# A change to a kernel

A Trainium2 kernel in raw Bass. Each change is traced through the code before it is run; then its result is given, and at the end why.

## The inputs

From the reference program:

~~~python
kernel_name = 'mk_gnn_preln_d1_gnn_r16_1d33c8'
~~~

The reference program's inputs, by name, type and shape:

~~~text
x: float32 [6250, 128]
src: int32 [106250]
dst: int32 [106250]
L0_gnn_W1: float32 [128, 256]
L0_gnn_b1: float32 [256]
L0_gnn_We1: float32 [512, 1]
L0_gnn_be1: float32 [1]
L0_gnn_Wn1: float32 [256, 256]
L0_gnn_bn1: float32 [256]
L0_gnn_We2: float32 [512, 1]
L0_gnn_be2: float32 [1]
L0_gnn_W2: float32 [256, 128]
L0_gnn_b2: float32 [128]
~~~

## The kernel

This version passes the check below. Parts that the changes do not touch are left out, as marked.

~~~python
from contextlib import ExitStack
import concourse.bass as bass
from concourse import mybir
PART = 128
NODES, FEAT = 6250, 128
HID = 2 * FEAT
EDGES = 106250
NODE_TILES = -(-NODES // PART)
LAST_ROWS = NODES - (NODE_TILES - 1) * PART
NODES_PAD = NODE_TILES * PART
EDGE_TILES = -(-EDGES // PART)
UNROLL = 16
LAG = 6
BLOCKS = -(-(EDGE_TILES - 1 + NODE_TILES) // PART)
TABLE = BLOCKS * PART
SPARE = NODE_TILES
PAD_DST = SPARE * PART
GROUP = 7
NODE_TURNS = NODE_TILES // GROUP
# ... lines 20 to 23 left out
FIRST_AHEAD = 8
N_RING = 4
SOURCE, ONE = HID, HID + 1
ROW = HID + 2
ROW1 = FEAT + 2
WIDTH = (FEAT, FEAT + 1, ROW, FEAT)
SOURCES = (None, FEAT + 1, SOURCE)
TAB1_ACT = 2
# ... lines 32 to 34 left out
HALF = 416
HALF_EACH = 4
HALF_PART = HALF // HALF_EACH
HALF_TURNS = HALF // UNROLL
NUMBER = 511
HALF_PAIRS = HALF + NODE_TILES - 1
# ... lines 41 to 43 left out
DENSE_STEPS = GROUPS * NODE_TILES
BLOCK = GROUP_TILES * PART
CHUNK = 7
CHUNKS = 3 * DENSE_STEPS // CHUNK
WINDOW = 8
WINDOWS = DENSE_TILES * PART // WINDOW
CELLS = WINDOW * NODE_TILES
APART = CELLS + WINDOW
SLOTS = HALF + WINDOWS
SLOT_PART = SLOTS // 2
SLOT_COLS = -(-SLOTS // PART)
QUAD = 4
PAIR_QUADS, SLOT_QUADS = HALF_PAIRS // QUAD, SLOTS // QUAD
REGIONS, REGION = 5, 512
FIRST_BANKS = BANKS - REGIONS - 1
C_RING, LM_RING, S_RING = 3, 3, 3
C_TILE = NODE_TILES * PART
FLUSH = PART // WINDOW
FLUSHES = SLOTS // FLUSH
# ... lines 63 to 65 left out
SURE = HALF // FLUSH
PAIRS_FROM, PAIRS_EARLY = 2 * FLUSH, 176
DENSE_FROM = FLUSH * (SURE + 2) + 10
PIECE_LAG, PIECE_SPLIT = 4, 4
LAST_SLOT = DENSE_FROM + FLUSH * (DENSE_TILES - 1) + 2 * PIECES_EACH + PIECE_LAG
TURNS = LAST_SLOT // QUAD + 1
DENSE_BANKS = GROUP_TILES
NARROW = (1, 3)
# ... lines 74 to 79 stand in the diff
GATE_LEAD = W_RING - 1
ADDED = [(HALF_PAIRS + DENSE_TILES) * k for k in (1, 2, 3, 4)]
FAR = 5000.0
def pairs_at(s):
    early = SURE * FLUSH
    if s <= early:
        return max(s - PAIRS_FROM, 0) * PAIRS_EARLY // (early - PAIRS_FROM)
    return min(PAIRS_EARLY + (s - early) * (HALF_PAIRS - PAIRS_EARLY) // (SLOTS - early - FLUSH), HALF_PAIRS)
def piece_slot(t, i):
    return DENSE_FROM + FLUSH * t + 2 * i
# ... lines 90 to 93 left out
LN_EPS, NORM_EPS = 1e-05, 1e-12
def gnn_kernel(nc, x, src, dst, W1, b1, We1, be1, Wn1, bn1, We2, be2, W2, b2,
# ... lines 96 to 103 left out
    with ctx:
# ... lines 105 to 112 left out
        ident = sb("ident", [PART, PART + 1])
        iota = sb("iota", [PART, PART])
        node_no = sb("node_no", [PART, NODE_TILES])
        pair_no = sb("pair_no", [PART, BLOCKS])
        ones = sb("ones", [PART, PART])
        step1 = sb("step1", [PART, G_RING * PART])
        w1e = step1[:, 0:ROW]
        b1e_bc = step1[:, ROW:2 * ROW]
# ... lines 121 to 123 left out
        b1_col = sb("b1_col", [PART, 2])
# ... lines 125 to 136 left out
        slot_cols = sb("slot_cols", [PART, 6, SLOT_COLS])
        slot_i = sb("slot_i", [PART, 3, SLOT_COLS], i32)
        slot_rows = sb("slot_rows", [6 * SLOT_COLS, PART], i32)
        pair_dst = sb("pair_dst", [PART, HALF_PAIRS])
        gate2 = sb("gate2", [PART, 4 * PART])
        w1n, b1n_bc = gate2[:, 0:HID], gate2[:, HID:2 * HID]
# ... lines 143 to 146 left out
        lower = sb("lower", [PART, NODE_TILES])
# ... lines 148 to 156 left out
        tab1 = acc1[:, 0:NODE_TILES, :]
        source3 = sb("source3", [PART, NODE_TILES])
        xn = xbuf[:, 0:NODE_TILES, :]
        stat = sb("stat", [PART, 2, NODE_TILES])
        roots = sb("roots", [PART, 2, NODE_TILES])
        mean = sb("mean", [PART, NODE_TILES])
# ... lines 163 to 170 left out
        credit = sb("credit", [PART, 10])
# ... lines 172 to 174 left out
        def within(whole, at, shape, dt=fp32):
# ... lines 176 to 179 left out
            part = whole[:, at:at + words]
            part = part if dt == fp32 else part.bitcast(dt)
# ... lines 182 to 184 left out
        in_half_tile = within(spare_rows[0:HALF_PART, :], 0, [HALF_EACH, HALF_PAIRS])
        half_src = within(spare_rows[0:HALF_PART, :], HALF_EACH * HALF_PAIRS, [HALF_EACH, PART], i32)
        half_src_f = within(spare_rows[0:HALF_PART, :], HALF_EACH * (HALF_PAIRS + PART), [HALF_EACH, PART])
        dense_rel = within(spare_rows[0:HALF_PART, :], HALF_EACH * (HALF_PAIRS + 2 * PART), [HALF_EACH, PART], i32)
        dense_win = within(spare_rows[0:HALF_PART, :], HALF_EACH * (HALF_PAIRS + 3 * PART), [HALF_EACH, PART], i32)
        first_bc = within(spare_rows, 5 * TABLE, [TABLE])
        squares = within(spare_rows, 6 * TABLE, [NODE_TILES, FEAT])
# ... lines 192 to 207 left out
        last_row = within(spare_sums[0:1, :], (4 * GROUP + 3 * BLOCKS) * PART, [PART])
        first = (within(spare_rows[0:1, :], 6 * TABLE + NODE_TILES * FEAT, [TABLE]),
                 within(between[0:1, :], GROUP * TABLE // 2, [TABLE]))
        w1T, b1_rep = within(gate2[:, :], 0, [2, PART]), within(gate2[:, :], 2 * PART, [2, PART])
# ... lines 212 to 217 left out
        count_to = within(spare_acc[0:1, :], 3 * turn_slots, [1 + turn_slots], i32)
# ... lines 219 to 221 left out
        in_tile = within(spare_acc[0:HALF_PART, :], at_slots, [HALF_EACH, SLOTS])
        at_half = at_slots + HALF_EACH * SLOTS
        slot_no = within(spare_acc, at_half, [SLOTS])
        dense_key = within(spare_acc[0:HALF_PART, :], at_half + SLOTS, [HALF_EACH, PART])
        half_key = within(spare_acc[0:HALF_PART, :], at_half + SLOTS + 4 * PART, [HALF_EACH, PART])
        half_dst = within(spare_acc[0:HALF_PART, :], at_half + SLOTS + 4 * PART, [HALF_EACH, PART], i32)
        at_small = at_half + SLOTS + 8 * PART
        ends_i, half_ends_i = (within(spare_acc[0:HALF_PART, :], at_small + 8 * k, [2, HALF_EACH], i32) for k in range(2))
        ends, half_ends = (within(spare_acc[0:HALF_PART, :], at_small + 16 + 8 * k, [2, HALF_EACH]) for k in range(2))
        dense_off, half_off = (within(spare_acc[0:HALF_PART, :], at_small + 32 + 4 * k, [HALF_EACH]) for k in range(2))
        low_bc = within(spare_acc, at_small + 40, [1])
        spare_w = weights[:, :, :].rearrange("p a b -> p (a b)")
        dense_dst = within(spare_w[0:HALF_PART, :], 0, [HALF_EACH, PART], i32)
        dense_src = within(spare_w[0:HALF_PART, :], 4 * PART, [HALF_EACH, PART], i32)
        dense_lo = within(spare_w[0:HALF_PART, :], 4 * PART, [HALF_EACH, PART])
# ... lines 237 to 245 left out
        lo_col, cell_col = (within(tab_area, at_cols + k * SLOTS, [SLOTS]) for k in range(2))
        cell_no = within(tab_area, at_cols + 2 * SLOTS, [CELLS], f16)
# ... lines 248 to 253 left out
        ps_high = ctx.enter_context(nc.psum_tensor("ps_high", [PART, REGIONS * REGION], fp32))
        ps = [ctx.enter_context(nc.psum_tensor(f"ps{i}", [PART, REGION], fp32)) for i in range(BANKS - REGIONS)] + [
            ps_high[:, REGION * i:REGION * (i + 1)] for i in range(REGIONS)]
        ld_src, ld_first, ld_nodes, ld_const, ld_w = (sem(n) for n in ("ld_src", "ld_first", "ld_nodes", "ld_const", "ld_w"))
        ld_x, ld_x_last, ld_x2 = sem("ld_x"), sem("ld_x_last"), sem("ld_x2")
        const_ready, pads_ready = sem("const_ready"), sem("pads_ready")
# ... lines 260 to 265 left out
        dve_chain = sem("dve_chain")
        first_ready, first_sent, first_moved = (sem(n) for n in ("first_ready", "first_sent", "first_moved"))
        src_ready, setup_block, setup_moved = (sem(n) for n in ("src_ready", "setup_block", "setup_moved"))
        sums_begun, slot_cols_ready, slot_rows_sent = sem("sums_begun"), sem("slot_cols_ready"), sem("slot_rows_sent")
        slot_rows_ready, ld_slot_rows = sem("slot_rows_ready"), sem("ld_slot_rows")
# ... lines 271 to 273 left out
        tile_chain, lower_chain, lower_done = sem("tile_chain"), sem("lower_chain"), sem("lower_done")
        lower_ready, deg_ready, sqrt_need, sqrt_done = sem("lower_ready"), sem("deg_ready"), sem("sqrt_need"), sem("sqrt_done")
        centred, squared = sem("centred"), sem("squared")
        tab_ready, tab_stored = [sem(f"tab_ready{k}") for k in range(2)], [sem(f"tab_stored{k}") for k in range(4)]
        w1T_sent, w1T_ready, b1_rep_ready, w_prod, w_prod_ready = (
            sem(n) for n in ("w1T_sent", "w1T_ready", "b1_rep_ready", "w_prod", "w_prod_ready"))
# ... lines 280 to 292 left out
        scale1_ready, tab1_by_act = sem("scale1_ready"), sem("tab1_by_act")
        half_ready, low_sent, ld_half, ld_half_gather, ld_slots = (sem(n) for n in ("half_ready", "low_sent", "ld_half", "ld_half_gather", "ld_slots"))
        keys_ready, in_tile_ready, lo_ready, cols_sent, cols_taken = (
            sem(n) for n in ("keys_ready", "in_tile_ready", "lo_ready", "cols_sent", "cols_taken"))
        half_tile_ready, half_cols_sent, half_taken, tables_ready, half_rows_ready = (
            sem(n) for n in ("half_tile_ready", "half_cols_sent", "half_taken", "tables_ready", "half_rows_ready"))
# ... lines 299 to 311 left out
        def dense_sum(k, j):
            if k not in NARROW:
                return ps[j][:, 0:WIDTH[k]]
            at = (j - NARROW_BANK.index(NARROW_BANK[j])) * WIDTH[k]
# ... lines 316 to 322 left out
        def quad_loader(engine, *parts):
            loaded = []
            def load(end):
                while len(loaded) * QUAD < min(end, HALF_PAIRS):
                    at = slice(len(loaded) * QUAD, (len(loaded) + 1) * QUAD)
# ... lines 328 to 333 left out
        def load_eight(engine, part, i, top, step=1):
# ... lines 335 to 366 left out
        def _(sp):
# ... lines 368 to 397 left out
            sp.dma_start(dense_dst[:, :, :], dst_s[bass.ds(dense_at, HALF), :].rearrange(by_part, q=HALF_PART)).then_inc(ld_half, 16)
            sp.dma_start(dense_src[:, :, :], src_s[bass.ds(dense_at, HALF), :].rearrange(by_part, q=HALF_PART)).then_inc(ld_half, 16)
            with nc.allow_non_contiguous_dma("first destination of each edge tile"):
                for late in range(2):
                    sp.dma_start(ends_i[:, late, :].unsqueeze(2), dst_s[bass.ds(dense_at + late, HALF), 0:1].rearrange(by_part, q=HALF_PART)).then_inc(ld_half, 16)
                    sp.dma_start(half_ends_i[:, late, :].unsqueeze(2), dst_s[bass.ds(gathered_at + late, HALF), 0:1].rearrange(by_part, q=HALF_PART)).then_inc(ld_half_gather, 16)
            sp.dma_start(half_dst[:, :, :], dst_s[bass.ds(gathered_at, HALF), :].rearrange(by_part, q=HALF_PART)).then_inc(ld_half_gather, 16)
            sp.dma_start(half_src[:, :, :], src_s[bass.ds(gathered_at, HALF), :].rearrange(by_part, q=HALF_PART)).then_inc(ld_src, 16)
            def store(k, tab, lo, n):
                sp.dma_start(node_view(tables[k])[:, lo:lo + n, :], tab[:, lo:lo + n, :]).then_inc(tab_stored[k], 16)
            def store_products(k, tab, phase):
                for lo, n in PIECES:
                    sp.wait_ge(tiles_read, GROUP + NODE_TILES * phase + lo + n)
                    store(k, tab, lo, n)
            def relay_pass(k):
                for i in range(HALF_TURNS):
                    entered = nc.values_load_multi_w_load_instructions(
                        entry_row[0:1, i * UNROLL:(i + 1) * UNROLL], engines=[SYN], min_val=1, max_val=HALF_PAIRS + 1,
                        skip_runtime_bounds_check_because="entries are bounded when they are made")[1]
                    for u in range(UNROLL):
                        sp.wait_ge(landed[u], tiles_before(k) + 16 * (i + 1))
                        sp.sem_inc(tiles_landed[k], 1)
                        sp.wait_ge(pairs_done[k], entered[u] & NUMBER)
# ... lines 421 to 432 stand in the diff
            with nc.allow_non_contiguous_dma("numbers of slots in turns of eight, and of flushes"):
                for part, to in enumerate((cell_to, zero_to)):
                    sp.dma_start(to, slot_row(part).rearrange("c (i u) -> c i u", u=2 * QUAD)).then_inc(ld_slot_rows, 16)
                sp.dma_start(done_from.rearrange("p (c m) -> p c m", c=SLOT_COLS), slot_row(2)).then_inc(ld_slot_rows, 16)
                sp.dma_start(count_to[:, 1:].rearrange("p (c m) -> p c m", c=SLOT_COLS), slot_row(3)).then_inc(ld_slot_rows, 16)
# ... lines 438 to 443 stand in the diff
                if i < NODE_TURNS - 1:
                    sp.wait_ge(pool_scaled, i + 1)
                else:
                    sp.wait_ge(tab_ready[1], i - NODE_TURNS + 2)
                store(1, tabg, lo, n)
            relay_pass(1)
            store_products(2, tab3, 1)
            relay_pass(2)
            for lo, n in PIECES:
                sp.wait_ge(tiles_read, GROUP + NODE_TILES * 2 + lo + n)
                store(3, tab4, lo, n)
# ... lines 455 to 457 left out
            sp.wait_ge(sqrt_need, 2)
# ... lines 459 to 469 left out
        def _(pool):
            nc.gpsimd.memset(xbuf[:, NODE_TILES - 1, :], 0.0).then_inc(pads_ready, 1)
            nc.gpsimd.memset(credit[:, 2:3], 0.0).then_inc(tiles_sent, GROUP)
            nc.gpsimd.memset(credit[:, 3:4], 0.0).then_inc(tiles_done, GROUP)
            nc.gpsimd.memset(credit[:, 4:5], 0.0).then_inc(tiles_read, GROUP)
            nc.gpsimd.memset(credit[:, 5:6], 0.0).then_inc(h_squared, GROUP)
            nc.gpsimd.memset(credit[:, 6:7], 0.0).then_inc(coarse_ready, GROUP)
            nc.gpsimd.memset(credit[:, 7:8], 0.0).then_inc(lb_idx_ready, 2)
            nc.gpsimd.memset(xbuf[:, SPARE, :], 0.0).then_inc(acc_cleared, 1)
            nc.gpsimd.memset(no_cells[:, :], 0.0).then_inc(acc_cleared, 1)
            nc.gpsimd.memset(minus[:, 0, :], -float(APART)).then_inc(acc_cleared, 1)
            nc.gpsimd.memset(minus[:, 1, :], -float(PART)).then_inc(acc_cleared, 1)
# ... lines 482 to 501 left out
            def gather_pass(k):
                pool.wait_ge(tab_stored[k], 16 * (NODE_TURNS if k == 0 else len(PIECES)))
                for t in range(HALF):
                    ahead = min(UNROLL, FIRST_AHEAD + t // 4)
                    if t >= ahead:
                        pool.wait_ge(slots_free, tiles_before(k) + t - ahead + LAG + 1)
# ... lines 508 to 514 left out
            def scale_rows(i):
                t = bass.ds(i * GROUP, GROUP)
                pool.wait_ge(scale_ready, i + 1)
                nc.gpsimd.tensor_tensor(tabg[:, t, 0:FEAT], xbuf[:, t, :],
                                        row_scale[:, t].unsqueeze(2).to_broadcast([PART, GROUP, FEAT]), ALU.mult).then_inc(pool_scaled, 1)
            pool.wait_ge(setup_moved, 1)
            gather_pass(0)
            pool.wait_ge(pairs_added, ADDED[0])
            def clear_turn(i):
                nc.gpsimd.tensor_copy(accg[:, bass.ds(i * GROUP, GROUP), :],
                                      ident[:, PART:PART + 1].unsqueeze(2).to_broadcast([PART, GROUP, ROW1])).then_inc(acc2_cleared, 1)
# ... lines 526 to 537 left out
            with pool.Fori(0, NODE_TURNS) as i:
                for u in range(1, GROUP, 2):
                    pool.wait_ge(tiles_sent, tile_count(2, i, u) + 1)
                    nc.gpsimd.tensor_copy(staged[:, u, :].unsqueeze(1), acc3[:, bass.ds(i * GROUP + u, 1), 0:HID]).then_inc(odd_staged, 1)
            gather_pass(3)
        @block.scalar
        def _(act):
            act.dma_start(order[:, 1, :], by_partition(1)).then_inc(ld_order, 16)
            act.dma_start(node_no[:, :], node_no_in).then_inc(ld_nodes, 16)
            act.dma_start(pair_no[:, :], pair_no_in).then_inc(ld_const, 16)
            act.dma_start(ident[:, 0:PART], ident_in).then_inc(ld_const, 16)
            act.dma_start(iota[:, :], iota_in).then_inc(ld_const, 16)
            act.dma_start(last_row[:, :], last_row_in).then_inc(ld_const, 16)
            act.dma_start(half_no[:, :, :], half_no_in).then_inc(ld_slots, 16)
            act.dma_start(slot_no[:, :], slot_no_in).then_inc(ld_slots, 16)
            act.wait_ge(first_sent, 1)
            for h in range(2):
                act.activation(first_bc[:, h * (TABLE // 2):(h + 1) * (TABLE // 2)], ps[h][:, 0:TABLE // 2], ACT.Copy).then_inc(first_moved, 1)
            act.wait_ge(first_moved, 2)
            act.wait_ge(ld_nodes, 16)
            def sign_sums(k, h):
                act.wait_ge(lb_idx_ready, k + 1)
                for u in range(GROUP):
                    act.wait_ge(coarse_ready, k * GROUP + (u + 1))
                    act.activation(compared[:, u, :], first_bc[:, :], ACT.Sign, bias=node_no[:, bass.ds(k * GROUP + u, 1)], scale=-1.0,
                                   accum_out=coarse[:, h, u:u + 1]).then_inc(coarse_ready, 1)
# ... lines 564 to 567 left out
            act.dma_start(w1e[:, 0:HID], W1).then_inc(ld_w, 16)
            act.dma_start(wn1e[:, :, 0:HID], Wn1.rearrange("(c p) n -> p c n", p=PART)).then_inc(ld_w, 16)
            with nc.allow_non_contiguous_dma("columns of weights and biases"):
                for part, (a, b) in enumerate(((0, HID), (HID, 2 * HID))):
                    act.dma_start(we1[:, :, part], We1[a:b, 0].rearrange("(c p) -> p c", p=PART)).then_inc(ld_w, 16)
                    act.dma_start(wn1e[:, :, HID + part], We2[a:b, 0].rearrange("(c p) -> p c", p=PART)).then_inc(ld_w, 16)
                act.dma_start(b1_col[:, :], b1.rearrange("(c p) -> p c", p=PART)).then_inc(ld_w, 16)
                act.dma_start(bn1_col[:, :], bn1.rearrange("(c p) -> p c", p=PART)).then_inc(ld_w, 16)
            act.dma_start(b1e_bc[:, 0:HID], b1.partition_broadcast(PART)).then_inc(ld_w, 16)
            act.dma_start(w2[:, :, :], W2.rearrange("(c p) n -> p c n", p=PART)).then_inc(ld_w, 16)
# ... lines 578 to 589 stand in the diff
            root(1, roots[:, :, :], stat[:, :, :])
            act.wait_ge(scale1_ready, 1)
            with act.Fori(NODE_TILES - TAB1_ACT * GROUP, NODE_TILES) as j:
                act.activation(tab1[:, bass.ds(j, 1), :].rearrange("p o f -> p (o f)"), xbuf[:, bass.ds(j, 1), :].rearrange("p o f -> p (o f)"),
                               ACT.Relu, scale=row_scale[:, bass.ds(j, 1)]).then_inc(tab1_by_act, 1)
            by_act = NODE_TILES - TAB1_ACT * GROUP
            act.wait_ge(tab_ready[0], NODE_TURNS - TAB1_ACT)
# ... lines 597 to 614 stand in the diff
            def read_tile(t):
                act.wait_ge(flushed, 16 * (t + SURE + 1))
                if t >= C_IN:
                    act.wait_ge(widened, PIECES_EACH * (t - C_IN + 1))
                act.dma_start(c_in[:, t % C_IN, :], counts[1 + t, :, :]).then_inc(count_in_landed, 16)
            def widen(t, i):
                n = PIECES_EACH * t + i
                if i == 0:
                    act.wait_ge(count_in_landed, 16 * (t + 1))
                ins = act.activation(wide[:, n % WIDE_RING, :], c_in[:, t % C_IN, i * PIECE * PART:(i + 1) * PIECE * PART], ACT.Copy)
# ... lines 625 to 670 left out
            def move_turned(i, u):
                act.wait_ge(tiles_sent, tile_count(0, i, u) + (GROUP + 1))
                act.wait_ge(tiles_done, tile_count(0, i, u) + 1)
                act.activation(turned_sb[:, u, 0, :], ps[u % N_RING][:, ROW:ROW + PART], ACT.Copy).then_inc(tiles_turned, 1)
            def square(i, u):
                act.wait_ge(tiles_read, i * GROUP + (GROUP + u + 1))
                act.activation(att[:, bass.ds(i * GROUP + u, 1), :].rearrange("p o f -> p (o f)"), hbuf[:, u, HID:ROW], ACT.Copy)
                act.activation(hbuf[:, u, 0:HID], hbuf[:, u, 0:HID], ACT.Square,
                               accum_out=norm_sq[:, bass.ds(i * GROUP + u, 1)]).then_inc(h_squared, 1)
# ... lines 680 to 711 left out
            def read_counts(c):
                g, part = c * CHUNK % DENSE_STEPS // NODE_TILES, c % (NODE_TILES // CHUNK)
# ... lines 714 to 799 left out
            for j in range(GROUP * (NODE_TURNS - FIN_ACT), NODE_TILES):
                act.activation(acc4[:, j, :], acc4[:, j, :], ACT.Copy, scale=dinv2[:, j:j + 1]).then_inc(fin_scaled, 1)
        @block.tensor
        def _(pe):
            pe.wait_ge(const_ready, 1)
            pe.wait_ge(disorder_ready, 1)
            nc.tensor.matmul(ps[5][0:1, 0:1], disorder, ones[:, 0:1], start=True, stop=True).then_inc(disorder_sent, 1)
            pe.wait_ge(unsorted_ready, 1)
            with pe.If(load_unsorted(TEN) > 0):
                for r in range(2):
                    with pe.Fori(0, EDGE_TILES) as i:
                        pe.wait_ge(sort_hot_ready, i + (2 * EDGE_TILES * r + 1))
                        nc.tensor.matmul(ps[6][:, 0:PART], ones[:, :], sort_hot, start=True, stop=True).then_inc(sort_sent, 1)
# ... lines 813 to 823 left out
            nc.tensor.matmul(ps[6][:, 0:1], ones[0:1, :], half_f[0:1, 1:2], start=True, stop=True).then_inc(low_sent, 1)
# ... lines 825 to 831 left out
            pe.wait_ge(half_tile_ready, 1)
# ... lines 833 to 835 left out
            for k in range(HALF_EACH):
                last = nc.tensor.matmul(ps[6][0:1, 0:HALF_PAIRS], half_no[:, 2, k:k + 1], in_half_tile[:, k, :], start=(k == 0), stop=(k == HALF_EACH - 1))
            last.then_inc(half_cols_sent, 1)
            pe.wait_ge(first_moved, 2)
            pe.wait_ge(lo_ready, 2)
            pe.wait_ge(in_tile_ready, HALF_EACH)
            for c in range(2):
                at = slice(c * SLOT_PART, (c + 1) * SLOT_PART)
                for k in range(HALF_EACH):
                    nc.tensor.matmul(ps[c][:, 0:SLOT_PART], dense_key[:, k, :], in_tile[:, k, at], start=(k == 0), stop=False)
                nc.tensor.matmul(ps[c][:, 0:SLOT_PART], minus[:, 0, :], slot_no[0:1, at], start=False, stop=True).then_inc(cols_sent, 1)
            for c in range(2):
                at = slice(c * SLOT_PART, (c + 1) * SLOT_PART)
# ... lines 849 to 873 stand in the diff
                for at, right in ((0, we1[:, :, :]), (2, wn1e[:, :, 0:HID])):
                    n = right.shape[2]
                    for c in range(2):
# ... lines 877 to 882 stand in the diff
                    if u == 0:
                        first_pass.slots, first_pass.needs = first_pass.slots_next, first_pass.needs_next
                    if m % QUAD == 0:
                        pe.wait_ge(weights_ready, q + 1)
                        pe.wait_ge(tiles_landed[0], first_pass.needs[q % 2] & NUMBER)
                    ins = nc.tensor.matmul(ps[m % FIRST_BANKS][:, 0:FEAT], weights[:, m % (2 * QUAD), :],
                                           rows[:, bass.ds(first_pass.slots[u], 1), 0:FEAT].rearrange("p o f -> p (o f)"), start=True, stop=True)
# ... lines 890 to 892 left out
                    if u == 2 and m + 2 * QUAD < HALF_PAIRS:
# ... lines 894 to 908 left out
                def count(m):
# ... lines 910 to 914 left out
                    wide_clear = CELLS if m < DENSE_FROM else WINDOW
                    ins = nc.tensor.matmul(ps_high[:, bass.ds(first_pass.zero_at[u], wide_clear)], no_cells[:, 0:PART], no_cells[:, 0:wide_clear],
                                           start=True, stop=True, skip_group_check=True)
                    if m >= REGIONS - 2:
                        ins._wait_ge(cells_copied, m - (REGIONS - 2) + 1)
                    nc.tensor.matmul(ps_high[:, bass.ds(first_pass.cell_at[u], CELLS)], lo_hot[b % LM_RING][:, m % QUAD, :], cell_hot[b % LM_RING][:, m % QUAD, :],
                                     start=False, stop=True, skip_group_check=True).then_inc(cells_done, 1)
                    if u == QUAD // 2 and m + 2 * QUAD < SLOTS:
                        first_pass.cells_next = load_turn(2 * (m // (2 * QUAD) + 1))
                    if u == QUAD + QUAD // 2 and m + 2 * QUAD < SLOTS:
                        first_pass.zeros_next = load_turn(2 * (m // (2 * QUAD) + 1) + 1)
# ... lines 926 to 931 stand in the diff
                last.then_inc(cells_cleared, 1)
                pe.wait_ge(ld_slot_rows, 16 * 6)
                first_pass.cells_next, first_pass.zeros_next = load_turn(0), load_turn(1)
                first_pass.slots_next, first_pass.needs_next = load_eight(TEN, 1, 0, UNROLL - 1), load_eight(TEN, 2, 0, HALF, QUAD)
                for s in range(QUAD * TURNS):
                    if s < SLOTS:
                        count(s)
# ... lines 939 to 996 left out
            def turn1(i, u, m):
                pe.wait_ge(tiles_staged, m + 1)
                pe.wait_ge(tiles_read, m + (GROUP + 1 - bank_gap(u)))
                nc.tensor.transpose(ps[u % N_RING][:, ROW:ROW + PART], staged[:, u, 0:FEAT], ident[:, 0:PART]).then_inc(tiles_sent, 1)
            def product1(i, u, m):
                pe.wait_ge(tiles_turned, m + 1)
                nc.tensor.matmul(ps[u % N_RING][:, 0:ROW], turned_sb[:, u, 0, :], w1e[:, :], start=True, stop=True, skip_group_check=True).then_inc(tiles_done, 1)
            def middle_tiles():
# ... lines 1005 to 1009 left out
                def sums_product(j):
# ... lines 1011 to 1014 left out
                    for c in range(2):
                        at = slice(c * PART, (c + 1) * PART)
# ... lines 1017 to 1067 left out
        def _(v):
            steps = [0]
            def chain(ins):
                steps[0] += 1
                ins.then_inc(dve_chain, 1)
                v.wait_ge(dve_chain, steps[0])
# ... lines 1074 to 1078 left out
            nc.vector.scalar_tensor_tensor(within(spare_rows, 0, [TABLE]), order[:, 0, :], 0.0, order[:, 1, :], ALU.add, ALU.is_gt,
                                           accum_out=disorder).then_inc(disorder_ready, 1)
# ... lines 1081 to 1083 left out
            with v.If(load_unsorted(VEC) > 0):
                v.wait_ge(ld_const, 64)
                nc.vector.tensor_scalar(sort_tri, iota[:, :], pair_no[:, 0:1], None, ALU.is_gt).then_inc(sort_added, 1)
                for r in range(2):
# ... lines 1088 to 1106 left out
                    at = round_steps * r + 1 + counting * EDGE_TILES
                    nc.vector.tensor_tensor(sort_rank, sort_base, ident[:, 0:PART], ALU.mult).then_inc(sort_step, 1)
                    v.wait_ge(sort_step, at + 1)
                    nc.vector.tensor_reduce(sort_pos_f, sort_rank, AX.X, ALU.add).then_inc(sort_step, 1)
                    v.wait_ge(sort_step, at + 2)
                    nc.vector.tensor_scalar(sort_hot, ones[:, :], sort_pos_f, None, ALU.mult).then_inc(sort_based, 1)
# ... lines 1113 to 1137 left out
            nc.vector.tensor_scalar(half_f[:, 2:3], half_f[:, 0:1], -float(HALF), 1.0, ALU.mult, ALU.add).then_inc(half_ready, 1)
            def bound_tile(k, h):
                v.wait_ge(coarse_ready, k * GROUP + 2 * GROUP)
                nc.vector.tensor_scalar(coarse[:, h, :], coarse[:, h, :], 0.5, TABLE / 2 - 1.0, ALU.mult, ALU.add).then_inc(tile_chain, 1)
                v.wait_ge(tile_chain, k * 2 + 1)
                nc.vector.tensor_single_scalar(coarse_tile[:, h, :], coarse[:, h, :], 0.0, ALU.max).then_inc(tile_chain, 1)
                v.wait_ge(tile_chain, k * 2 + 2)
                nc.vector.tensor_copy(lb_idx[:, h, :], coarse_tile[:, h, :]).then_inc(lb_idx_ready, 1)
            def bound_in_tile(k, h, use):
                v.wait_ge(got_bound[h], use * (16 * GROUP) + 16 * GROUP)
                at = bass.ds(k * GROUP, GROUP)
                nc.vector.tensor_tensor(below[:, h, :, :], bound_rows[:, h, :, :],
                                        node_no[:, at].unsqueeze(2).to_broadcast([PART, GROUP, PART]), ALU.is_lt).then_inc(lower_chain, 1)
                v.wait_ge(lower_chain, k * 2 + 1)
                nc.vector.tensor_reduce(inside[:, h, :], below[:, h, :, :], AX.X, ALU.add).then_inc(lower_chain, 1)
                v.wait_ge(lower_chain, k * 2 + 2)
                nc.vector.scalar_tensor_tensor(lower[:, at], coarse_tile[:, h, :], float(PART), inside[:, h, :], ALU.mult, ALU.add).then_inc(lower_done, 1)
# ... lines 1155 to 1157 left out
            nc.vector.tensor_scalar(entry_row[:, LAG - 1:], first[1][:, bass.ds(half_at, HALF)], half_f[:, 2:3], float(HALF_PAIRS + 1),
                                    ALU.add, ALU.min).then_inc(half_rows_ready, 1)
# ... lines 1160 to 1163 left out
            v.wait_ge(ld_half_gather, 48)
            v.wait_ge(ld_slots, 32)
            nc.vector.tensor_scalar(half_off, half_no[:, 2, :], -float(PART), None, ALU.mult)
            chain(nc.vector.tensor_scalar(dense_off, half_no[:, 2, :], -float(WINDOW), low_bc[0:HALF_PART, :], ALU.mult, ALU.subtract))
            chain(nc.vector.tensor_scalar(ends_i[:, :, :], ends_i[:, :, :], low_bc[0:HALF_PART, :], 0.0, ALU.subtract, ALU.max))
            nc.vector.tensor_single_scalar(half_ends_i[:, :, :], half_ends_i[:, :, :], SHIFT, ALU.arith_shift_right)
            chain(nc.vector.tensor_single_scalar(ends_i[:, :, :], ends_i[:, :, :], WINDOW.bit_length() - 1, ALU.arith_shift_right))
            nc.vector.tensor_tensor(half_ends[:, :, :], half_ends_i[:, :, :], half_no[:, 0:2, :], ALU.add)
# ... lines 1172 to 1215 stand in the diff
            chain(single(pair_row[:, 1, :], pair_row[:, 2, :], 15.0, ALU.add))
# ... lines 1217 to 1227 stand in the diff
            def region(part, ahead):
                chain(single(t, w, float(ahead), ALU.add))
                chain(single(q, t, 205.0, ALU.mult))
                chain(single(q, q, 10, ALU.arith_shift_right))
                chain(nc.vector.scalar_tensor_tensor(q, q, -float(REGIONS), t, ALU.mult, ALU.add))
                chain(single(slot_cols[:, part, :], q, float(REGION), ALU.mult))
            def ring_of(tile):
# ... lines 1235 to 1240 stand in the diff
            rooted(1)
            chain(nc.vector.reciprocal(roots[:, :, :], roots[:, :, :]))
            nc.vector.tensor_tensor(row_scale[:, :], roots[:, 0, :], dinv, ALU.mult).then_inc(scale1_ready, 1)
            v.wait_ge(scale1_ready, 1)
            def by_node(col, i, n=FEAT):
                return col[:, GROUP * i:GROUP * (i + 1)].unsqueeze(2).to_broadcast([PART, GROUP, n])
            for i in range(NODE_TURNS - TAB1_ACT):
# ... lines 1248 to 1276 stand in the diff
            def first_pass():
                def weigh(q):
                    nc.vector.tensor_tensor(weights[:, q % 2 * QUAD:(q % 2 + 1) * QUAD, :], iota[:, :].unsqueeze(1).to_broadcast([PART, QUAD, PART]),
                                            pair_dst[:, q * QUAD:(q + 1) * QUAD].unsqueeze(2).to_broadcast([PART, QUAD, PART]),
                                            ALU.is_equal).then_inc(weights_ready, 1)
                def add(node, sums):
                    acc = xbuf[:, bass.ds(node, 1), :].rearrange("p o f -> p (o f)")
# ... lines 1284 to 1320 left out
            def half_pass(k, acc):
                low = load_half(VEC, 2, LOW_TILES)
                known = {"sums": ADDED[k - 1]}
                def weigh(m):
                    slot, column = weights[:, m % W_RING, :], slice(m, m + 1)
                    if k < 3:
                        v.wait_ge(gates_ready, HALF_PAIRS * (k - 1) + m + 1)
# ... lines 1328 to 1389 left out
            def hidden(i, u):
                j = i * GROUP + u
                scale = dinv[:, bass.ds(j, 1)]
# ... lines 1393 to 1442 left out
            def last_reader(i):
                end = GROUP * ROW * (i + 1) - 1
# ... lines 1445 to 1461 left out
            ahead = 4
# ... lines 1463 to 1492 left out
def kernel(x, src, dst, L0_gnn_W1, L0_gnn_b1, L0_gnn_We1, L0_gnn_be1, L0_gnn_Wn1, L0_gnn_bn1,
# ... lines 1494 to 1503 left out
    def half_numbers():
        tile = np.arange(HALF, dtype=np.float32)
        begin, end = tile.copy(), tile + 1
        begin[0], end[-1] = -FAR, FAR
        return np.stack([begin, end, -tile]).reshape(3, HALF_PART, HALF_EACH).transpose(1, 0, 2)
    arrays = {
# ... lines 1510 to 1518 left out
        "slot_no": np.tile(np.arange(SLOTS, dtype=np.float32), (PART, 1)),
# ... lines 1520 to 1530 left out
~~~

## The check

Each version is built for the chip and then run in the instruction-level simulator with its race detector on. The run must end, and the outputs must be finite and agree with the reference within bounds. A version can fail by a data race, a semaphore race, a deadlock, NaN or inf, wrong values, a read of memory that it has not written, or a refusal by the build. The simulator fills memory that was never written with NaN and refuses most reads of bytes that still belong to an earlier tile.

## Change 1, to the kernel above

~~~diff
--- before.py
+++ after.py
@@ -74,6 +74,7 @@
 GATE_BANKS, GATE_TILES = 3, 4
 NARROW_BANK = (0, 0, 0, 1, 1)
 SHIFT_TILES, SHIFT_EVERY = 2, 4
+CENTRED_FIRST = NODE_TILES // 2
 SHIFTS = -(-NODE_TILES // SHIFT_TILES)
 PAIR_BANKS = BANKS - DENSE_BANKS
 LEAD = PAIR_BANKS - 1
@@ -421,12 +422,6 @@
                         sp.sem_inc(slots_free, 1)
             for k in range(4):
                 sp.sem_inc(pairs_done[k], 1)
-            for i in range(NODE_TURNS):
-                if i < NODE_TURNS - TAB1_ACT:
-                    sp.wait_ge(tab_ready[0], i + 1)
-                else:
-                    sp.wait_ge(tab1_by_act, GROUP * (i + 1 - (NODE_TURNS - TAB1_ACT)))
-                store(0, tab1, GROUP * i, GROUP)
             def slot_row(part):
                 return slot_rows[part * SLOT_COLS:(part + 1) * SLOT_COLS, :]
             sp.wait_ge(slot_rows_ready, 1)
@@ -438,6 +433,12 @@
                 for part in range(2):
                     sp.dma_start(flush_to[:, :, part].rearrange("p (c i) -> p c i", c=SLOT_COLS),
                                  slot_row(4 + part)[:, FLUSH - 1::FLUSH]).then_inc(ld_slot_rows, 16)
+            for i in range(NODE_TURNS):
+                if i < NODE_TURNS - TAB1_ACT:
+                    sp.wait_ge(tab_ready[0], i + 1)
+                else:
+                    sp.wait_ge(tab1_by_act, GROUP * (i + 1 - (NODE_TURNS - TAB1_ACT)))
+                store(0, tab1, GROUP * i, GROUP)
             sp.wait_ge(half_rows_ready, 2)
             relay_pass(0)
             for i, (lo, n) in enumerate(PIECES):
@@ -578,12 +579,28 @@
             act.dma_start(b2_bc[:, :], b2.partition_broadcast(PART)).then_inc(ld_w, 16)
             act.dma_start(be[:, 0:1], be1.partition_broadcast(PART)).then_inc(ld_w, 16)
             act.dma_start(be[:, 1:2], be2.partition_broadcast(PART)).then_inc(ld_w, 16)
-            act.wait_ge(centred, 1)
-            for j in range(NODE_TILES):
-                act.activation(squares[:, j, :], xn[:, j, :], ACT.Square, accum_out=stat[:, 0, j:j + 1]).then_inc(squared, 1)
             act.wait_ge(setup_block, 1)
             act.activation(edge_src[:, :].rearrange("p (q k) -> p k q", k=HALF_EACH), ps[4][:, 0:HALF].rearrange("p (k q) -> p k q", k=HALF_EACH),
                            ACT.Copy).then_inc(setup_moved, 1)
+            def square_inputs(begin, end):
+                for j in range(begin, end):
+                    act.activation(squares[:, j, :], xn[:, j, :], ACT.Square, accum_out=stat[:, 0, j:j + 1]).then_inc(squared, 1)
+            act.wait_ge(const_ready, 1)
+            act.wait_ge(ld_w, 16 * 13)
+            act.wait_ge(centred, 1)
+            square_inputs(0, CENTRED_FIRST)
+            act.wait_ge(w1T_sent, 1)
+            act.activation(w1T[:, :, :], ps[4][:, 0:HID].rearrange("p (c n) -> p c n", c=2), ACT.Copy).then_inc(w1T_ready, 1)
+            for c in range(2):
+                act.activation(b1_rep[:, c, :], ones[:, :], ACT.Copy, scale=b1_col[:, c:c + 1]).then_inc(b1_rep_ready, 1)
+            act.wait_ge(centred, 2)
+            square_inputs(CENTRED_FIRST, NODE_TILES)
+            act.wait_ge(w_prod, 1)
+            act.activation(w1e[:, HID:ROW], ps[6][:, 0:2], ACT.Copy).then_inc(w_prod_ready, 1)
+            act.activation(w1n[:, :], ps[6][:, 2:2 + HID], ACT.Copy).then_inc(w_prod_ready, 1)
+            act.wait_ge(w_prod, 2)
+            act.activation(b1e_bc[:, HID:ROW], ps[5][:, 0:2], ACT.Copy).then_inc(w_prod_ready, 1)
+            act.activation(b1n_bc[:, :], ps[5][:, 2:2 + HID], ACT.Copy).then_inc(w_prod_ready, 1)
             def root(n, dst_ap, src_ap):
                 act.wait_ge(sqrt_need, n)
                 act.activation(dst_ap, src_ap, ACT.Sqrt).then_inc(sqrt_done, 1)
@@ -597,18 +614,6 @@
             act.activation(xbuf[:, 0:by_act, :], tab1[:, 0:by_act, :], ACT.Copy).then_inc(sums_begun, 1)
             act.wait_ge(tab1_by_act, TAB1_ACT * GROUP)
             act.activation(xbuf[:, by_act:NODE_TILES, :], tab1[:, by_act:NODE_TILES, :], ACT.Copy).then_inc(sums_begun, 1)
-            act.wait_ge(w1T_sent, 1)
-            act.activation(w1T[:, :, :], ps[4][:, 0:HID].rearrange("p (c n) -> p c n", c=2), ACT.Copy).then_inc(w1T_ready, 1)
-            act.wait_ge(const_ready, 1)
-            act.wait_ge(ld_w, 16 * 13)
-            for c in range(2):
-                act.activation(b1_rep[:, c, :], ones[:, :], ACT.Copy, scale=b1_col[:, c:c + 1]).then_inc(b1_rep_ready, 1)
-            act.wait_ge(w_prod, 1)
-            act.activation(w1e[:, HID:ROW], ps[6][:, 0:2], ACT.Copy).then_inc(w_prod_ready, 1)
-            act.activation(w1n[:, :], ps[6][:, 2:2 + HID], ACT.Copy).then_inc(w_prod_ready, 1)
-            act.wait_ge(w_prod, 2)
-            act.activation(b1e_bc[:, HID:ROW], ps[5][:, 0:2], ACT.Copy).then_inc(w_prod_ready, 1)
-            act.activation(b1n_bc[:, :], ps[5][:, 2:2 + HID], ACT.Copy).then_inc(w_prod_ready, 1)
             act.wait_ge(ld_slot_rows, 16 * 6)
             act.wait_ge(tables_ready, 1)
             act.wait_ge(cells_cleared, 1)
@@ -849,25 +854,18 @@
                 for k in range(HALF_EACH):
                     last = nc.tensor.matmul(ps[2 + c][:, 0:SLOT_PART], dense_lo[:, k, :], in_tile[:, k, at], start=(k == 0), stop=(k == HALF_EACH - 1))
                 last.then_inc(cols_sent, 1)
-            pe.wait_ge(setup_moved, 1)
-            pe.wait_ge(lower_ready, 1)
-            nc.tensor.matmul(ps[4][:, 0:NODE_TILES], ident[:, 1:PART + 1], lower[:, 0:NODE_TILES], start=True, stop=False, skip_group_check=True)
-            nc.tensor.matmul(ps[4][:, 0:NODE_TILES - 1], last_row[:, :], lower[0:1, 1:NODE_TILES],
-                             start=False, stop=True, skip_group_check=True).then_inc(deg_ready, 1)
             for c in range(SLOT_COLS):
                 n = min(PART, SLOTS - c * PART)
                 for k in range(HALF_EACH):
                     last = nc.tensor.matmul(ps[7][0:n, c:c + 1], in_tile[:, k, c * PART:c * PART + n], half_no[:, 2, k:k + 1],
                                             start=(k == 0), stop=(k == HALF_EACH - 1), skip_group_check=True)
             last.then_inc(cols_sent, 1)
-            pe.wait_ge(slot_cols_ready, 1)
-            nc.tensor.transpose(ps[7][0:6 * SLOT_COLS, PART:2 * PART], slot_cols[:, :, :].rearrange("p a c -> p (a c)"),
-                                ident[:, 0:PART]).then_inc(slot_rows_sent, 1)
-            pe.wait_ge(half_rows_ready, 2)
+            pe.wait_ge(setup_moved, 1)
             pe.wait_ge(ld_w, 16 * 13)
             for c in range(2):
                 last = nc.tensor.transpose(ps[4][:, c * PART:(c + 1) * PART], w1e[:, c * PART:(c + 1) * PART], ident[:, 0:PART])
             last.then_inc(w1T_sent, 1)
+            pe.wait_ge(half_rows_ready, 2)
             pe.wait_ge(w1T_ready, 1)
             pe.wait_ge(b1_rep_ready, 2)
             for bank, left in ((6, w1T), (5, b1_rep)):
@@ -877,6 +875,13 @@
                         last = nc.tensor.matmul(ps[bank][:, at:at + n], left[:, c, :], right[:, c, :],
                                                 start=(c == 0), stop=(c == 1), skip_group_check=True)
                 last.then_inc(w_prod, 1)
+            pe.wait_ge(slot_cols_ready, 1)
+            nc.tensor.transpose(ps[7][0:6 * SLOT_COLS, PART:2 * PART], slot_cols[:, :, :].rearrange("p a c -> p (a c)"),
+                                ident[:, 0:PART]).then_inc(slot_rows_sent, 1)
+            pe.wait_ge(lower_ready, 1)
+            nc.tensor.matmul(ps[4][:, 0:NODE_TILES], ident[:, 1:PART + 1], lower[:, 0:NODE_TILES], start=True, stop=False, skip_group_check=True)
+            nc.tensor.matmul(ps[4][:, 0:NODE_TILES - 1], last_row[:, :], lower[0:1, 1:NODE_TILES],
+                             start=False, stop=True, skip_group_check=True).then_inc(deg_ready, 1)
             def first_pass():
                 def multiply(m):
                     u, q, turn = m % (2 * QUAD), m // QUAD, m // (2 * QUAD)
@@ -926,6 +931,7 @@
                 def load_turn(i):
                     return load_some(TEN, cell_turns, i, 2 * QUAD, (REGIONS - 1) * REGION)
                 pe.wait_ge(slot_rows_ready, 1)
+                pe.wait_ge(sqrt_need, 1)
                 for r in range(REGIONS):
                     last = nc.tensor.matmul(ps_high[:, r * REGION:(r + 1) * REGION], no_cells[:, 0:PART], no_cells[:, :],
                                             start=True, stop=True, skip_group_check=True)
@@ -1172,44 +1178,51 @@
             chain(nc.vector.scalar_tensor_tensor(ends[:, :, :], ends_i[:, :, :], float(WINDOWS), half_no[:, 0:2, :], ALU.min, ALU.add))
             v.wait_ge(ld_src, 16)
             nc.vector.tensor_copy(half_src_f[:, :, :], half_src[:, :, :]).then_inc(src_ready, 1)
-            bound_tile(1, 1)
-            bound_in_tile(0, 0, 0)
             def by_edge(col):
                 return col.unsqueeze(2).to_broadcast([HALF_PART, HALF_EACH, PART])
+            def half_places(k):
+                chain(nc.vector.tensor_scalar(in_half_tile[:, k, :], slot_no[0:HALF_PART, 0:HALF_PAIRS], half_ends[:, 0, k:k + 1], None, ALU.is_ge))
+                chain(nc.vector.scalar_tensor_tensor(in_half_tile[:, k, :], slot_no[0:HALF_PART, 0:HALF_PAIRS], half_ends[:, 1, k:k + 1],
+                                                     in_half_tile[:, k, :], ALU.is_lt, ALU.mult))
+            def centre(begin, end):
+                for j in range(begin, end):
+                    ins = nc.vector.tensor_scalar(xn[:, j, :], xn[:, j, :], mean[:, j:j + 1], None, ALU.subtract)
+                ins.then_inc(centred, 1)
+            bound_tile(1, 1)
+            nc.vector.tensor_tensor(half_key[:, :, :], half_dst[:, :, :], by_edge(half_off), ALU.add)
+            for k in range(HALF_EACH // 2):
+                half_places(k)
+            bound_in_tile(0, 0, 0)
+            for k in range(HALF_EACH // 2, HALF_EACH):
+                half_places(k)
+            nc.vector.tensor_copy(credit[:, 9:10], ones[:, 0:1]).then_inc(half_tile_ready, 1)
+            bound_tile(2, 0)
             chain(nc.vector.tensor_tensor(dense_rel[:, :, :], dense_dst[:, :, :], by_edge(dense_off), ALU.add))
             chain(nc.vector.tensor_single_scalar(dense_win[:, :, :], dense_rel[:, :, :], WINDOW.bit_length() - 1, ALU.arith_shift_right))
             chain(nc.vector.tensor_single_scalar(dense_rel[:, :, :], dense_rel[:, :, :], WINDOW - 1, ALU.bitwise_and))
             chain(nc.vector.tensor_single_scalar(dense_dst[:, :, :], dense_src[:, :, :], SHIFT, ALU.arith_shift_right))
             chain(nc.vector.tensor_single_scalar(dense_src[:, :, :], dense_src[:, :, :], PART - 1, ALU.bitwise_and))
-            bound_tile(2, 0)
+            chain(nc.vector.scalar_tensor_tensor(dense_rel[:, :, :], dense_dst[:, :, :], float(WINDOW), dense_rel[:, :, :], ALU.mult, ALU.add))
+            nc.vector.scalar_tensor_tensor(dense_key[:, :, :], dense_win[:, :, :], float(APART), dense_rel[:, :, :], ALU.mult, ALU.add).then_inc(lo_ready, 1)
+            nc.vector.tensor_copy(dense_lo[:, :, :], dense_src[:, :, :]).then_inc(lo_ready, 1)
             bound_in_tile(1, 1, 0)
+            bound_tile(3, 1)
+            for k in range(HALF_EACH):
+                chain(nc.vector.tensor_scalar(in_tile[:, k, :], slot_no[0:HALF_PART, :], ends[:, 0, k:k + 1], None, ALU.is_ge))
+                nc.vector.scalar_tensor_tensor(in_tile[:, k, :], slot_no[0:HALF_PART, :], ends[:, 1, k:k + 1], in_tile[:, k, :],
+                                               ALU.is_lt, ALU.mult).then_inc(in_tile_ready, 1)
+            bound_in_tile(2, 0, 1)
+            bound_tile(4, 0)
             v.wait_ge(ld_x, 16)
             v.wait_ge(ld_x_last, 16)
             chain(nc.vector.tensor_reduce(mean[:, :], xn, AX.X, ALU.add))
             chain(nc.vector.tensor_single_scalar(mean[:, :], mean[:, :], 1.0 / FEAT, ALU.mult))
-            bound_tile(3, 1)
-            bound_in_tile(2, 0, 1)
-            nc.vector.tensor_tensor(xn, xn, mean[:, :].unsqueeze(2).to_broadcast([PART, NODE_TILES, FEAT]),
-                                    ALU.subtract).then_inc(centred, 1)
-            bound_tile(4, 0)
             bound_in_tile(3, 1, 1)
-            chain(nc.vector.scalar_tensor_tensor(dense_rel[:, :, :], dense_dst[:, :, :], float(WINDOW), dense_rel[:, :, :], ALU.mult, ALU.add))
-            nc.vector.scalar_tensor_tensor(dense_key[:, :, :], dense_win[:, :, :], float(APART), dense_rel[:, :, :], ALU.mult, ALU.add).then_inc(lo_ready, 1)
-            nc.vector.tensor_copy(dense_lo[:, :, :], dense_src[:, :, :]).then_inc(lo_ready, 1)
-            nc.vector.tensor_tensor(half_key[:, :, :], half_dst[:, :, :], by_edge(half_off), ALU.add)
-            for k in range(HALF_EACH):
-                chain(nc.vector.tensor_scalar(in_half_tile[:, k, :], slot_no[0:HALF_PART, 0:HALF_PAIRS], half_ends[:, 0, k:k + 1], None, ALU.is_ge))
-                chain(nc.vector.scalar_tensor_tensor(in_half_tile[:, k, :], slot_no[0:HALF_PART, 0:HALF_PAIRS], half_ends[:, 1, k:k + 1],
-                                                     in_half_tile[:, k, :], ALU.is_lt, ALU.mult))
-            nc.vector.tensor_copy(credit[:, 9:10], ones[:, 0:1]).then_inc(half_tile_ready, 1)
             bound_tile(5, 1)
+            centre(0, CENTRED_FIRST)
             bound_in_tile(4, 0, 2)
-            for k in range(HALF_EACH):
-                chain(nc.vector.tensor_scalar(in_tile[:, k, :], slot_no[0:HALF_PART, :], ends[:, 0, k:k + 1], None, ALU.is_ge))
-                nc.vector.scalar_tensor_tensor(in_tile[:, k, :], slot_no[0:HALF_PART, :], ends[:, 1, k:k + 1], in_tile[:, k, :],
-                                               ALU.is_lt, ALU.mult).then_inc(in_tile_ready, 1)
             bound_tile(6, 0)
-            bound_in_tile(5, 1, 2)
+            centre(CENTRED_FIRST, NODE_TILES)
             single, both = nc.vector.tensor_single_scalar, nc.vector.tensor_scalar
             v.wait_ge(half_cols_sent, 1)
             chain(both(pair_row[:, 2, :], ps[6][0:1, 0:HALF_PAIRS], -1.0, 1.0, ALU.mult, ALU.add))
@@ -1217,11 +1230,7 @@
             chain(single(pair_row[:, 1, :], pair_row[:, 1, :], UNROLL - 1, ALU.bitwise_and))
             chain(nc.vector.tensor_tensor(pair_row[:, 0, :], slot_no[0:1, 0:HALF_PAIRS], ps[6][0:1, 0:HALF_PAIRS], ALU.add))
             nc.vector.tensor_copy(pair_dst[:, :], ps[5][:, 0:HALF_PAIRS]).then_inc(half_rows_ready, 1)
-            v.wait_ge(squared, NODE_TILES)
-            nc.vector.tensor_scalar(stat[:, 0, :], stat[:, 0, :], 1.0 / FEAT, LN_EPS, ALU.mult, ALU.add)
-            bound_in_tile(NODE_TURNS - 1, 0, NODE_TURNS // 2)
-            v.wait_ge(lower_done, NODE_TURNS)
-            nc.vector.tensor_copy(credit[:, 8:9], ones[:, 0:1]).then_inc(lower_ready, 1)
+            bound_in_tile(5, 1, 2)
             w, q, t = (slot_i[:, k, :] for k in range(3))
             chain(nc.vector.memset(slot_cols[:, :, :], 0.0))
             chain(nc.vector.memset(w, 0))
@@ -1235,6 +1244,34 @@
                 chain(single(q, tile, 43.0, ALU.mult))
                 chain(single(q, q, 7, ALU.arith_shift_right))
                 return nc.vector.scalar_tensor_tensor(q, q, -3.0, tile, ALU.mult, ALU.add)
+            v.wait_ge(cols_sent, 5)
+            chain(nc.vector.tensor_tensor(w[:, 0:SLOT_COLS - 1], pair_no[:, 0:SLOT_COLS - 1], ps[7][:, 0:SLOT_COLS - 1], ALU.add))
+            last_slots = SLOTS - (SLOT_COLS - 1) * PART
+            chain(nc.vector.tensor_tensor(w[0:last_slots, SLOT_COLS - 1:], pair_no[0:last_slots, SLOT_COLS - 1:SLOT_COLS],
+                                          ps[7][0:last_slots, SLOT_COLS - 1:SLOT_COLS], ALU.add))
+            for part, ahead in enumerate((0, 1, REGIONS - 1)):
+                region(part, ahead)
+            chain(single(t, w, FLUSH.bit_length() - 1, ALU.arith_shift_right))
+            chain(nc.vector.tensor_copy(slot_cols[:, 5, :], t))
+            chain(ring_of(t))
+            chain(single(w, w, FLUSH - 1, ALU.bitwise_and))
+            chain(nc.vector.scalar_tensor_tensor(slot_cols[:, 3, :], q, float(C_TILE // WINDOW), w, ALU.mult, ALU.add))
+            chain(single(t, t, 2.0, ALU.add))
+            chain(ring_of(t))
+            nc.vector.tensor_copy(slot_cols[:, 4, :], q).then_inc(slot_cols_ready, 1)
+            nc.vector.memset(count_to[:, 0:1], 0).then_inc(tables_ready, 1)
+            bound_in_tile(NODE_TURNS - 1, 0, NODE_TURNS // 2)
+            v.wait_ge(lower_done, NODE_TURNS)
+            nc.vector.tensor_copy(credit[:, 8:9], ones[:, 0:1]).then_inc(lower_ready, 1)
+            nc.vector.tensor_copy(cell_no, slot_no[:, 0:CELLS])
+            for c in range(2):
+                at = slice(c * SLOT_PART, (c + 1) * SLOT_PART)
+                nc.vector.tensor_scalar(cell_col[:, at], ps[c][:, 0:SLOT_PART], -1.0, float(CELLS), ALU.max, ALU.min)
+                nc.vector.tensor_copy(lo_col[:, at], ps[2 + c][:, 0:SLOT_PART])
+            v.wait_ge(slot_rows_sent, 1)
+            nc.vector.tensor_copy(slot_rows[:, :], ps[7][0:6 * SLOT_COLS, PART:2 * PART]).then_inc(slot_rows_ready, 1)
+            v.wait_ge(squared, NODE_TILES)
+            nc.vector.tensor_scalar(stat[:, 0, :], stat[:, 0, :], 1.0 / FEAT, LN_EPS, ALU.mult, ALU.add)
             v.wait_ge(deg_ready, 1)
             chain(nc.vector.tensor_tensor(stat[:, 1, :], ps[4][:, 0:NODE_TILES], lower[:, 0:NODE_TILES], ALU.subtract))
             nc.vector.tensor_scalar(stat[:, 1, :], stat[:, 1, :], 0.0, 1.0, ALU.max, ALU.add).then_inc(sqrt_need, 1)
@@ -1248,29 +1285,6 @@
                 at = slice(GROUP * i, GROUP * (i + 1))
                 nc.vector.scalar_tensor_tensor(tab1[:, at, :], xn[:, at, :], 0.0, by_node(row_scale, i),
                                                ALU.max, ALU.mult).then_inc(tab_ready[0], 1)
-            v.wait_ge(cols_sent, 5)
-            chain(nc.vector.tensor_tensor(w[:, 0:SLOT_COLS - 1], pair_no[:, 0:SLOT_COLS - 1], ps[7][:, 0:SLOT_COLS - 1], ALU.add))
-            last_slots = SLOTS - (SLOT_COLS - 1) * PART
-            chain(nc.vector.tensor_tensor(w[0:last_slots, SLOT_COLS - 1:], pair_no[0:last_slots, SLOT_COLS - 1:SLOT_COLS],
-                                          ps[7][0:last_slots, SLOT_COLS - 1:SLOT_COLS], ALU.add))
-            nc.vector.tensor_copy(cell_no, slot_no[:, 0:CELLS])
-            for c in range(2):
-                at = slice(c * SLOT_PART, (c + 1) * SLOT_PART)
-                nc.vector.tensor_scalar(cell_col[:, at], ps[c][:, 0:SLOT_PART], -1.0, float(CELLS), ALU.max, ALU.min)
-                nc.vector.tensor_copy(lo_col[:, at], ps[2 + c][:, 0:SLOT_PART])
-            for part, ahead in enumerate((0, 1, REGIONS - 1)):
-                region(part, ahead)
-            chain(single(t, w, FLUSH.bit_length() - 1, ALU.arith_shift_right))
-            chain(nc.vector.tensor_copy(slot_cols[:, 5, :], t))
-            chain(ring_of(t))
-            chain(single(w, w, FLUSH - 1, ALU.bitwise_and))
-            chain(nc.vector.scalar_tensor_tensor(slot_cols[:, 3, :], q, float(C_TILE // WINDOW), w, ALU.mult, ALU.add))
-            chain(single(t, t, 2.0, ALU.add))
-            chain(ring_of(t))
-            nc.vector.tensor_copy(slot_cols[:, 4, :], q).then_inc(slot_cols_ready, 1)
-            nc.vector.memset(count_to[:, 0:1], 0).then_inc(tables_ready, 1)
-            v.wait_ge(slot_rows_sent, 1)
-            nc.vector.tensor_copy(slot_rows[:, :], ps[7][0:6 * SLOT_COLS, PART:2 * PART]).then_inc(slot_rows_ready, 1)
             v.wait_ge(half_rows_ready, 2)
             v.wait_ge(acc_cleared, 4)
             v.wait_ge(sums_begun, 2)
~~~

### Trace

1. The hunks in order:
 - Constants: `CENTRED_FIRST = NODE_TILES // 2`, which is 24 of 49.
 - SP: the seven `store(0, tab1, ...)` move behind the six `ld_slot_rows` DMAs.
 - ACT: `setup_moved` moves ahead of the squares. The squares split 24/25 on `centred` 1 and 2. The `w1T`, `b1_rep` and `w_prod` copies (banks 4, 6, 5; `gate2`, `step1`) move from after `sums_begun` to before `root`.
 - PE: the order becomes slot columns (bank 7), `w1T` transposes (bank 4), `w_prod` (banks 6, 5), slot-row transpose (bank 7), degree matmuls (bank 4). The region clear gains `pe.wait_ge(sqrt_need, 1)`.
 - DVE: the setup is reordered, with `half_places`, `centre(begin, end)`, the bound calls interleaved, and the slot tables and `slot_rows` ahead of the degrees and `tab1`.

2. SP. It now waits `slot_rows_ready` before `tab_ready[0]`. Does DVE need a `tab1` store before `slot_rows_ready`? DVE reaches `slot_rows` through `cols_sent`, `lower_done` and `slot_rows_sent`; none comes from SP's stores. The six DMAs (2+1+1+2) still meet `16 * 6`. Each store still has its own wait, `tab_ready[0]` or `tab1_by_act`, so the data order is unchanged.

3. Is there a cycle between DVE, ACT and PE?
 - ACT finishes its sign sums first. `sign_sums(6)` needs `lb_idx_ready >= 7`, which is credit 2 plus bound_tile 0..4. `bound_tile(4, 0)` precedes every DVE wait on later ACT work, so it closes.
 - PE's half tables need `half_tile_ready`, now earlier. The column matmuls need `lo_ready` 2 and `in_tile_ready` 4, all before `centre`.
 - PE then waits `setup_moved`, issued by ACT before any `centred` wait, and sends `w1T`.
 - ACT waits `centred` 1, squares 24 tiles, waits `w1T_sent`, copies, then waits `centred` 2. DVE's two `centre` calls need only loads and bounds.
 - PE waits `half_rows_ready` 2, reached by DVE after `half_cols_sent`, then `w1T_ready` and `b1_rep_ready` from ACT. `w_prod` follows, then `slot_cols_ready`, for which DVE needs from PE only `cols_sent` 5, already sent.
 - DVE sets `lower_ready` before waiting `slot_rows_sent`. PE sends slot rows before needing `lower_ready`. Then come `squared` 49, `deg_ready`, `sqrt_need`, and PE's clear.
 - ACT's `root(1)` follows `w_prod` 2, which PE has already passed. No cycle among the printed waits.

4. Bound ring counts. DVE issues bound_tile 1, in 0, tile 2, in 1, tile 3, in 2, tile 4, in 3, tile 5, in 4, tile 6, in 5, in 6. `tile_chain` waits `k * 2 + 1` and `lower_chain` waits `k * 2 + 1` both see k ascending. Could bound_tile(k+2) overwrite `coarse_tile[:, h, :]` before bound_in_tile(k) reads it? Tile 2 is after in 0, 3 after 1, 4 after 2, 5 after 3 and 6 after 4. `lb_idx[:, h]` is likewise overwritten only after `got_bound[h]` of its former use. That holds.

5. Bank 4. The former order was source copy, degrees, `w1T`; the new one is source copy, `w1T`, degrees. PE waits `setup_moved` before the transposes, and `w1T_ready` (ACT's read complete) before going on to the degree matmuls. DVE reads the degrees after `deg_ready`. Could the clear of `ps_high` overtake that read, now that `slot_rows_ready` comes first? Regions are `ps[3]` to `ps[7]`, so `ps[4]` is included. `pe.wait_ge(sqrt_need, 1)` follows the op that consumes `stat[:, 1, :]`, itself behind the chained read of `ps[4]`. Closed.

6. Banks 5 and 6. `w_prod` writes follow `half_rows_ready` 2, whose last increment is the `pair_dst` copy from `ps[5]`, behind the chained `pair_row` reads of `ps[6]`. ACT reads bank 6 after `w_prod` 1 and bank 5 after 2. Does the clear wait for those ACT reads? `sqrt_need` 1 rests on `squared`, which ACT increments before them, so it does not cover them. In the former text ACT read them later still, after `tab1_by_act`, and the printed waits up to `slot_rows_ready` did not cover them either. The place where `first_pass` is called and any `w_prod_ready` wait there are left out, and the change touches neither. The printed lines show no new exposure: the reads only move earlier.

7. Banks 3 and 7, and 0 to 2. `lo_col` reads `ps[3]` before the `slot_rows` copy on DVE, a strict FIFO engine, and the clear waits on that copy's increment. Bank 7's `w` read is chained before `slot_cols_ready`, so the transpose into columns 128 on cannot meet it. `ps[0..1]` get new data only behind `weights_ready`, incremented later by DVE.

8. `gate2`. `w1n` covers `w1T`, and `b1n_bc` covers `b1_rep`. ACT writes `w1n` after `w_prod` 1, when bank 6's matmuls with `w1T` are done, and `b1n_bc` after `w_prod` 2. Same pairs as before. The names `b1_col`, `w1e` and `ones` are behind `ld_w` 13 and `const_ready`, both now waited ahead.

9. `centre`. Operands are `xn[:, j, :]` and the `[P, 1]` fp32 scalar `mean[:, j:j + 1]`, legal for VectorE; the scalar is chained, which the same-engine read-after-write warning in the Trainium skill's VectorE page asks for. Trips: j = 0..23, increment on 23; then 24..48, increment on 48. ACT squares 0..23 after 1 and 24..48 after 2. Does `centred` on the last alone cover the first 24? VectorE's queue is strict FIFO, so the last op's increment covers the ones before it. `squared` reaches 49 before `stat` is read. `tab1` reads `xn` much later, behind `squared`.

10. Aliases in `spare_rows`. BLOCKS = ceil(879 / 128) = 7 and TABLE = 896. `in_half_tile` covers 0..1855; `dense_win` ends at 4 * 976 = 3904; `first_bc` starts at 4480; `squares` starts at 5376 and ends at 11648. `half_places` before `bound_in_tile(0)` therefore cannot disturb the sign sums. `half_key` shares bytes with `half_dst` and is updated in place after `ld_half_gather` 48.

11. In-place dense keys. `dense_dst` and `dense_src` are chained before the `dense_rel` product; `dense_key` follows a chain, and `dense_lo` reads the masked `dense_src`. `in_tile` has its compare chained before its product. `half_ends` and `half_off` have later chained ops between them and their use.

12. `pair_no` is now read before `deg_ready`. Is its load ordered? `cols_sent` 5 follows PE's earlier work on `half_src`; the wait on `ld_const` itself sits in left-out lines.

13. `cell_no`, `cell_col` and `lo_col` in `tab_area` are now written before `deg_ready` but after `lower_done` 7. `last_row`, in `spare_sums`, is still to be read by the degree matmul. Whether `tab_area` meets it is set in left-out lines; no printed line shows an overlap. Bound rows are finished by then.

14. Forecast: each moved read has a printed wait, the added `sqrt_need` wait answers the one new hazard on bank 4, and the wait graph has an order. The riskiest new access is the clear of `ps_high` against the degree read, closed by `pe.wait_ge(sqrt_need, 1)`. The remaining doubt is an alias race over `tab_area`, possible only through unseen layouts. A pass is expected.

Verdict before the run: it passes the check (chance of passing: 77 in 100).

### Result

The version passed the check. It also gave the right result on a Trainium2 chip.

## Why change 1 passed

A near version failed with a data race:

~~~text
PsumBankConflict: PSUM bank conflict (core 0): DVE READ(ps_high) and the earlier PE WRITE(ps_high) both use PSUM bank 1, partitions 0-31, and nothing orders them: the earlier instruction is PE instruction #78 and engine DVE is only synchronized with PE instructions through #76.
Prior Instruction I-60565 :  PE Matmult out=[dt.float32@ps_high_set+512:[[2560, 128], [1, 512]]] in=[dt.float16@no_cells_set:[[512, 128], [1, 512]], dt.float16@no_cells_set:[[512, 128], [1, 128]]] start_tensor_calc=True stop_tensor_calc=True tile_size=(128, 128) tile_position=(0, 0) 
[cut]
~~~

From that version to this one:

~~~diff
--- before.py
+++ after.py
@@ -932,4 +932,5 @@
                     return load_some(TEN, cell_turns, i, 2 * QUAD, (REGIONS - 1) * REGION)
                 pe.wait_ge(slot_rows_ready, 1)
+                pe.wait_ge(sqrt_need, 1)
                 for r in range(REGIONS):
                     last = nc.tensor.matmul(ps_high[:, r * REGION:(r + 1) * REGION], no_cells[:, 0:PART], no_cells[:, :],
@@ -1263,4 +1264,9 @@
             v.wait_ge(lower_done, NODE_TURNS)
             nc.vector.tensor_copy(credit[:, 8:9], ones[:, 0:1]).then_inc(lower_ready, 1)
+            nc.vector.tensor_copy(cell_no, slot_no[:, 0:CELLS])
+            for c in range(2):
+                at = slice(c * SLOT_PART, (c + 1) * SLOT_PART)
+                nc.vector.tensor_scalar(cell_col[:, at], ps[c][:, 0:SLOT_PART], -1.0, float(CELLS), ALU.max, ALU.min)
+                nc.vector.tensor_copy(lo_col[:, at], ps[2 + c][:, 0:SLOT_PART])
             v.wait_ge(slot_rows_sent, 1)
             nc.vector.tensor_copy(slot_rows[:, :], ps[7][0:6 * SLOT_COLS, PART:2 * PART]).then_inc(slot_rows_ready, 1)
@@ -1280,9 +1286,4 @@
                 nc.vector.scalar_tensor_tensor(tab1[:, at, :], xn[:, at, :], 0.0, by_node(row_scale, i),
                                                ALU.max, ALU.mult).then_inc(tab_ready[0], 1)
-            nc.vector.tensor_copy(cell_no, slot_no[:, 0:CELLS])
-            for c in range(2):
-                at = slice(c * SLOT_PART, (c + 1) * SLOT_PART)
-                nc.vector.tensor_scalar(cell_col[:, at], ps[c][:, 0:SLOT_PART], -1.0, float(CELLS), ALU.max, ALU.min)
-                nc.vector.tensor_copy(lo_col[:, at], ps[2 + c][:, 0:SLOT_PART])
             v.wait_ge(half_rows_ready, 2)
             v.wait_ge(acc_cleared, 4)
~~~

After the reorder, `ps[4]`, a region of `ps_high`, carries the `w1T` transposes and then the degree sums, and the clear over `r in range(REGIONS)` overwrites it. `slot_rows_ready` now comes before DVE's read `ps[4][:, 0:NODE_TILES]`, so it no longer implies that this read is done. `pe.wait_ge(sqrt_need, 1)` restores that: `sqrt_need` is incremented by the op behind the chained read.

The near version lacked that wait. Its message gives PE's write at `ps_high_set+512`, which is `ps[4]`, and DVE synchronised only through PE instruction #76; the clear is #78. #76 is likely the second degree matmul, so the DVE read is likely the degree read (the part of the message shown does not print it).

The near version also left the `lo_col` copies after `tab1`. The one for `c = 1` reads `ps[3]`, the first region of the same clear, equally unordered. Here they stand before the `slot_rows` copy, whose increment the clear awaits; a fault from those copies alone is not run. In the kernel before the change, DVE made both reads ahead of `slot_rows_ready`, and that order protected them.

The rule is in the message (one bank, two engines, nothing orders them) and on the Trainium skill's PSUM page.

The trace in hindsight. The forecast was right. Steps 5 and 7 decided it: the degree read is covered by `sqrt_need`, and the `lo_col` copies precede the increment that the clear awaits. Steps 6, 12 and 13 rested on left-out lines: what orders the ACT reads of banks 5 and 6 against the clear, the wait for the `pair_no` load, and the layout of `tab_area`. The pass shows that the simulator found none of the three unordered. Step 12's phrase "follows PE's earlier work on `half_src`" is a guess that no printed wait supports.

To carry over. When a reorder moves a ready signal ahead of some PSUM reads, list every reader of every bank that the waiting instruction overwrites and check that a wait follows each read.
